# A change to a kernel

A Trainium2 kernel in raw Bass. Each change is traced through the code before it is run; then its result is given, and at the end why.

## The inputs

From the reference program:

~~~python
kernel_name = 'mk_gnn_preln_d1_gnn_r64_40eea1'
~~~

The reference program's inputs, by name, type and shape:

~~~text
x: float32 [100000, 128]
src: int32 [25000]
dst: int32 [25000]
edge_attr_64: float32 [25000, 64]
L0_gnn_msg_w1: float32 [192, 128]
L0_gnn_msg_b1: float32 [128]
L0_gnn_msg_w2: float32 [128, 128]
L0_gnn_msg_b2: float32 [128]
L0_gnn_upd_w1: float32 [256, 128]
L0_gnn_upd_b1: float32 [128]
L0_gnn_upd_w2: float32 [128, 128]
L0_gnn_upd_b2: float32 [128]
~~~

## The kernel

This version passes the check below. Parts that the changes do not touch are left out, as marked.

~~~python
import concourse.bass as bass
from concourse import mybir
from concourse.alu_op_type import AluOpType as ALU
from contextlib import ExitStack
def bass_preln_gnn(
    nc: bass.Bass,
    x: bass.AP,
    src: bass.AP,
    dst: bass.AP,
    edge_attr: bass.AP,
    msg_w1: bass.AP,
    msg_b1: bass.AP,
    msg_w2: bass.AP,
    msg_b2: bass.AP,
    upd_w1: bass.AP,
    upd_b1: bass.AP,
    upd_w2: bass.AP,
    upd_b2: bass.AP,
    out: bass.AP,
):
    f32 = mybir.dt.float32
    bf16 = mybir.dt.bfloat16
    i32 = mybir.dt.int32
    ACT = mybir.ActivationFunctionType
    AX = mybir.AxisListType
    NODES, D = x.shape
    EDGES, DE = edge_attr.shape
    EPS = 1e-5
    P = 128
    T = 16
    GN = P * T
    C = 4
    GE = P * C
    Q = T // 4
    G = -(-NODES // GN)
    LAST = G - 1
    R = 4
    QV = 2
    TV = 9
    AHEAD = 2
    assert 2 * DE == P and C == 4 and T == 16 and 8 < TV < 12
    assert G == -(-EDGES // GE) and LAST % R == 0
    NODE_LAST = NODES - GN
    EDGE_LAST = EDGES - GE
    CARRY_LAST = EDGE_LAST - 1 - (LAST - 1) * GE
    FAR = 1 << 20
    SQD = float(D) ** 0.5
    NT = T + 2 * C
    NB = 65
    FIRST = 2 * AHEAD * C
    STEPS = 8 + 2 + 4 * 4
    LN = 12
    NE = 6
    SB = 10
    SW = EDGES // SB
    HALVES = (SW // 2, SW // 4, SW // 20, SW // 100, SW // 500, 1)
    FLAT = 4 * SW + (4 + SB) * GE + 2
    assert SW * SB == EDGES
    ctx = ExitStack()
    with ctx:
        def sb(name, shape, dt=f32):
            return ctx.enter_context(nc.sbuf_tensor(name, shape, dt))
        def ps(name):
            return ctx.enter_context(nc.psum_tensor(name, [P, 512], f32))
        def sem(name):
            return ctx.enter_context(nc.semaphore(name))
        mask_dram = nc.dram_tensor("mask_dram", [G, GE], bf16, kind="Internal").ap()
        src_sorted = nc.dram_tensor("src_sorted", [EDGES, 1], i32, kind="Internal").ap()
        dst_sorted = nc.dram_tensor("dst_sorted", [EDGES, 1], i32, kind="Internal").ap()
        erow_dram = nc.dram_tensor("erow_dram", [G * GE, D], f32, kind="Internal").ap()
        attr_sorted = nc.dram_tensor("attr_sorted", [EDGES, DE], f32, kind="Internal").ap()
# ... lines 72 to 86 left out
        xin = [sb(f"xin{s}", [P, T, D]) for s in range(R)]
        y = [sb(f"y{s}", [P, T, D]) for s in range(2)]
        hT = [sb(f"hT{s}", [D, 512]) for s in range(2)]
        uT = [sb(f"uT{q}", [D, 4, P]) for q in range(Q)]
# ... lines 91 to 107 left out
        DEXT = FLAT - GE - 2
        dext = flat[0:G, DEXT:DEXT + GE + 2].bitcast(i32)
        d_prev, d_cur, d_next = dext[:, 0:GE], dext[:, 1:GE + 1], dext[:, 2:GE + 2]
        srow = ueT[0:G, :, :].rearrange("g c p -> g (c p)").bitcast(i32)
        gidx = sb("gidx", [G, 1], i32)
        bound = sb("bound", [G, 1])
        lastg = sb("lastg", [G, 1])
# ... lines 115 to 118 left out
        bad_sum = sb("bad_sum", [G, 2])
        mrow = sb("mrow", [G, GE], bf16)
        in_idx, out_idx = sb("in_idx", [P, G, 2, C], i32), sb("out_idx", [P, G, C], i32)
        starts = sb("starts", [P, G, C])
        first_idx = sb("first_idx", [P, 2, AHEAD, C], i32)
        row_idx = sb("row_idx", [P, G, C], i32)
        o_idx = sb("o_idx", [P, C], i32)
        rank_col, src_col, dst_col = (o_idx[0:G, n:n + 1] for n in range(3))
        skip = sb("skip", [P, 1])
# ... lines 128 to 130 left out
        bO = [ps("bO0"), ps("bO1")]
        bM, bE = ps("bM"), ps("bE")
        late_ps = bE[:, C * G:C * G + 1]
        s_x = [sem(f"s_x{s}") for s in range(R)]
        s_ea = [sem(f"s_ea{s}") for s in range(2)]
        s_mask = [sem(f"s_mask{s}") for s in range(2)]
        s_src = [sem(f"s_src{s}") for s in range(R)]
# ... lines 138 to 143 left out
        s_idc, s_bad = sem("s_idc"), sem("s_bad")
        s_sorted_keys = sem("s_sorted_keys")
        s_flag_ps, s_flag = sem("s_flag_ps"), sem("s_flag")
        s_mrow, s_idf, s_idx_ps, s_idx = sem("s_mrow"), sem("s_idf"), sem("s_idx_ps"), sem("s_idx")
# ... lines 148 to 154 left out
        v_seed, a_seed = sem("v_seed"), sem("a_seed")
        s_c2 = sem("s_c2")
        p_hT, p_ea, p_hs, p_hd = sem("p_hT"), sem("p_ea"), sem("p_hs"), sem("p_hd")
        p_pre, p_z, p_m, p_out, p_oute = (sem(n) for n in ("p_pre", "p_z", "p_m", "p_out", "p_oute"))
        a_hT, a_ea, a_hs, a_hd, a_u, a_z, a_ue = (sem(n) for n in ("a_hT", "a_ea", "a_hs", "a_hd", "a_u", "a_z", "a_ue"))
        v_run, v_out, v_oute = sem("v_run"), sem("v_out"), sem("v_oute")
# ... lines 161 to 163 left out
        s_wv, s_xs0 = sem("s_wv"), sem("s_xs0")
        s_ends, s_ends_ps, s_starts = sem("s_ends"), sem("s_ends_ps"), sem("s_starts")
        s_firsts, s_firsts_ps = sem("s_firsts"), sem("s_firsts_ps")
        s_base, s_in_idx, s_late_ps, s_late_flag = sem("s_base"), sem("s_in_idx"), sem("s_late_ps"), sem("s_late_flag")
# ... lines 168 to 170 left out
        s_skip, s_oi = sem("s_skip"), sem("s_oi")
# ... lines 172 to 180 left out
        sf, df, wf, same_next, bad, first = (part[:, n, :] for n in range(6))
        def wait(eng, s, count):
            if not (isinstance(count, int) and count <= 0):
                eng.wait_ge(s, count)
        def filled(i, k, slots):
            return (R // slots) * i + k // slots + 1
        def landed(g):
            return 2 * C * 16 * (g // R + 1) - (C * 16 if g % R == 0 else 0)
        def node_rows(t, base):
            return t[bass.ds(base, GN), :].rearrange("(p t) d -> p t d", t=T)
        def attr_rows(t, base):
            return t[bass.ds(base, GE), :].rearrange("(c p) d -> p c d", c=C)
        def col(v):
            return v.rearrange("(n a) -> n a", a=1)
        WV_LOADS, W_LOADS = 5 * 16, 8 * 16
        c2_quad = c2_rows.rearrange("p (a d) -> p a d", a=1).to_broadcast([P, 4, D])
        def quad_of(bank):
            return bank[:, :].rearrange("p (a d) -> p a d", a=4)
        block = ctx.enter_context(nc.Block())
        @block.sync
        def _(sp):
            def load_x(base, s):
                sp.dma_start(xin[s][:, :, :], node_rows(x, base)).then_inc(s_x[s], 16)
            def load_keys(d):
                for a, b in ((1, 33), (33, LAST)):
                    mid = bass.AP(tensor=d.tensor, offset=d.offset + a * GE - 1, ap=[[GE, b - a], [1, GE + 2]])
                    sp.dma_start(dext[a:b, :], mid).then_inc(s_dext, 16)
                sp.dma_start(dext[0:1, 1:GE + 2], d[0:GE + 1].rearrange("(a n) -> a n", a=1)).then_inc(s_dext, 16)
                sp.dma_start(dext[LAST:G, 0:GE + 1], d[EDGE_LAST - 1:EDGES].rearrange("(a n) -> a n", a=1)).then_inc(s_dext, 16)
            def load_src(v):
                sp.dma_start(srow[0:LAST, :], v[0:LAST * GE].rearrange("(g n) -> g n", n=GE)).then_inc(s_srow, 16)
                sp.dma_start(srow[LAST:G, :], v[EDGE_LAST:EDGES].rearrange("(g n) -> g n", n=GE)).then_inc(s_srow, 16)
            for n, d in enumerate((src, dst)):
                sp.dma_start(raw[n * AHEAD * C:(n + 1) * AHEAD * C, :],
                             d[0:AHEAD * GE].rearrange("(m p) -> m p", p=P)).then_inc(s_raw, 16)
            sp.wait_ge(s_fill, 2)
            load_keys(dst)
            load_src(src)
            sp.wait_ge(v_init, 2)
            for t, v in ((W1b[0][0:DE, :], msg_w1[D:D + DE, :]), (W1b[1][DE:P, :], msg_w1[D:D + DE, :]), (b1[:, :], col(msg_b1))):
                sp.dma_start(t, v).then_inc(s_w, 16)
            sp.wait_ge(s_flag, 1)
            unsorted = sp.value_load(flags[0:1, 0:1])
            with sp.If(unsorted != 0):
                for b in range(SB):
                    if b:
                        sp.wait_ge(r_step[b - 1], STEPS * GE + 1)
                    sp.dma_start(dst_blk, dst[b * SW:(b + 1) * SW].partition_broadcast(G)).then_inc(r_blk, 16)
                sp.wait_ge(r_rank, 1)
                def attr_column(c):
                    rest = edge_attr[0:LAST * GE, :].rearrange("(g n) d -> g n d", n=GE)[:, c, :]
                    sp.dma_start(attr_row[0:LAST, :], rest).then_inc(r_row, 16)
                    sp.dma_start(attr_row[LAST:G, :], edge_attr[bass.ds(c + EDGE_LAST, 1), :]).then_inc(r_row, 16)
# ... lines 234 to 248 left out
            def load_mask(g, s):
                m = mask_dram[bass.ds(g, 1), :].rearrange("a n -> (a n)")
                sp.dma_start(mask[s][:, :], m.partition_broadcast(P)).then_inc(s_mask[s], 16)
            def load_attr(base, s):
                with sp.If(unsorted != 0):
                    sp.dma_start(ea[s][:, :, :], attr_rows(attr_sorted, base)).then_inc(s_ea[s], 16)
                with sp.If(unsorted == 0):
                    sp.dma_start(ea[s][:, :, :], attr_rows(edge_attr, base)).then_inc(s_ea[s], 16)
            load_attr(0, 0)
            load_x(GN, 1)
            load_attr(GE, 1)
            load_x(2 * GN, 2)
            sp.wait_ge(s_mrow, 1)
            sp.dma_start(mask_dram, mrow[:, :]).then_inc(s_mstore, 16)
            sp.wait_ge(s_mstore, 16)
            load_mask(0, 0)
            load_mask(1, 1)
            def keep_rows(g, s):
                sp.wait_ge(v_oute, g + 1)
                sp.dma_start(erow_dram[bass.ds(g * GE, GE), :].rearrange("(p c) d -> p c d", c=C),
                             xd[s][:, :, :]).then_inc(s_keep[s], 16)
            def step(i, k):
                g = R * i + k
                static = isinstance(g, int)
                if not static or g > 0:
                    keep_rows(g - 1, (k - 1) % R)
                if not static or g + 3 <= LAST:
# ... lines 276 to 278 left out
                if not static or g + 2 <= LAST:
# ... lines 280 to 282 left out
                    load_attr(EDGE_LAST if static and g + 2 == LAST else (g + 2) * GE, k % 2)
                sp.wait_ge(v_out, Q * (g + 1))
                sp.dma_start(node_rows(out, g * GN), xin[k % R][:, :, :]).then_inc(s_store[k % R], 16)
            def last_step():
                k = LAST % R
                last_before = (LAST - 1) % R
                keep_rows(LAST - 1, last_before)
                sp.wait_ge(s_store[last_before], 16 * filled(0, LAST - 1, R))
                for q in range(Q):
                    sp.wait_ge(v_out, Q * LAST + q + 1)
                    sp.dma_start(node_rows(out, NODE_LAST)[:, 4 * q:4 * q + 4, :],
                                 xin[k][:, 4 * q:4 * q + 4, :]).then_inc(s_store[k], 16)
            for k in range(R):
                step(0, k)
# ... lines 297 to 306 left out
        def _(pool):
            def carry_wait(n=0):
                pool.tensor_tensor(out=pad[:, n:n + 1], in0=ident[0:1, 0:1], in1=ident[0:1, 0:1], op=ALU.add)
            pool.memset(dext[:, 0:1], -1).then_inc(s_fill, 1)
            pool.memset(dext[:, GE + 1:GE + 2], FAR).then_inc(s_fill, 1)
            pool.iota(gidx[:, :], pattern=[[0, 1]], base=0, channel_multiplier=1).then_inc(s_iota, 1)
            pool.memset(b2[:, :], 0.0).then_inc(s_zero, 1)
            pool.memset(ident[:, :], 0.0).then_inc(s_ident, 1)
# ... lines 315 to 319 left out
            def first_gather(n, t, g, landed_sem):
                for c in range(C):
                    pool.indirect_dma_start(t[:, c, :], None, x,
                                            bass.IndirectOffsetOnAxis(first_idx[:, n, g, c:c + 1], 0)).then_inc(landed_sem, 16)
# ... lines 324 to 342 left out
                def every(v):
                    return v.to_broadcast([G, SW])
# ... lines 345 to 409 left out
            def gather(n, t, g):
                for c in range(C):
                    pool.indirect_dma_start(t[:, c, :], None, x,
                                            bass.IndirectOffsetOnAxis(in_idx[:, g, n, c:c + 1], 0)).then_inc(s_src[g % R], 16)
            def scatter(g, table):
                for c in range(C):
                    pool.indirect_dma_start(out, bass.IndirectOffsetOnAxis(table[:, g, c:c + 1], 0), xd[g % R][:, c, :], None,
                                            bounds_check=NODES - 1, oob_is_err=False).then_inc(s_scat[g % R], 16)
            pool.wait_ge(s_in_idx, 2)
            for g in range(G):
# ... lines 420 to 428 left out
                if g == 1:
                    pool.wait_ge(s_idx, 2)
                    pool.wait_ge(s_late_flag, 1)
                    late = pool.value_load(flags[0:1, 1:2])
                if g > 0:
                    pool.wait_ge(v_oute, g)
                    pool.wait_ge(s_store[(g - 1) % R], 16 * ((g - 1) // R + 1))
                    scatter(g - 1, row_idx)
            for k in range(R):
                pool.wait_ge(s_scat[k], 16 * C * (LAST // R))
            with pool.If(late != 0):
# ... lines 440 to 442 left out
                with pool.Fori(0, LAST) as g:
                    pool.tensor_copy(o_idx[:, :], out_idx[:, g, :]).then_inc(s_oi, 1)
                    pool.dma_start(xd[1][:, :, :], erow_dram[bass.ds(g * GE, GE), :].rearrange("(p c) d -> p c d", c=C)).then_inc(s_back, 16)
                    pool.wait_ge(s_back, 16 * (g + 1))
                    pool.wait_ge(s_oi, g + 1)
                    carry_wait()
                    for c in range(C):
                        pool.indirect_dma_start(out, bass.IndirectOffsetOnAxis(o_idx[:, c:c + 1], 0), xd[1][:, c, :], None,
                                                bounds_check=NODES - 1, oob_is_err=False).then_inc(s_late, 16)
                    pool.wait_ge(s_late, 16 * C * (g + 1))
                    carry_wait(1)
            pool.wait_ge(v_oute, G)
            pool.wait_ge(s_store[LAST % R], 16 * (LAST // R + Q))
            scatter(LAST, out_idx)
            pool.wait_ge(s_scat[LAST % R], 16 * C * (LAST // R + 1))
        @block.scalar
        def _(act):
            def relu_scaled(o, i):
                return nc.scalar.activation(o, i, ACT.Relu, scale=SQD)
            def norm_tiles(s, r, js, first=False):
                for j in js:
                    last = nc.scalar.activation(y[s][:, j, :], xin[r][:, j, :], ACT.Identity,
                                                scale=rstd[s][:, j:j + 1], bias=shift[s][:, j:j + 1])
                    if first and j == TV - 1:
                        last.then_inc(s_y, 1)
                    if j == 3 * T // 4 - 1:
                        last.then_inc(s_y2, 1)
                    if j == T - 1:
                        last.then_inc(s_y3, 1)
            def norm_edges(s, r, js):
                for j in js:
                    t, tile, k = (xs[r], ys, j) if j < C else (xd[r], yd, j - C)
                    last = nc.scalar.activation(tile[s][:, k, :], t[:, k, :], ACT.Identity,
                                                scale=rstd[s][:, T + j:T + j + 1], bias=shift[s][:, T + j:T + j + 1])
                    if k == C - 1:
                        last.then_inc(s_ye, 1)
            act.dma_start(xin[0][:, :, :], node_rows(x, 0)).then_inc(s_x[0], 16)
            act.wait_ge(s_zero, 1)
            for t, v in ((W2[:, :], msg_w2), (U1b[:, :], upd_w1[D:2 * D, :]), (b2[:, 0:1], col(msg_b2)), (b2[:, 32:33], col(msg_b2)),
                         (b2[:, 64:65], col(msg_b2))):
                act.dma_start(t, v).then_inc(s_wv, 16)
            for t, v in ((U1a[:, :], upd_w1[0:D, :]), (c1[:, :], col(upd_b1)), (W1a[:, :], msg_w1[0:D, :]),
                         (U2[:, :], upd_w2), (c2[:, 0:D], upd_b2.partition_broadcast(P))):
                act.dma_start(t, v).then_inc(s_w, 16)
            def root(chain, j=slice(0, NT)):
                act.wait_ge(s_ln, LN * chain + 6)
                nc.scalar.activation(st_root[:, j], st_v[:, j], ACT.Sqrt).then_inc(s_root, 1)
            act.wait_ge(s_w2t_ps, 1)
            nc.scalar.activation(W2T[:, :], bM[:, 0:D], ACT.Copy).then_inc(s_w2t, 1)
            act.wait_ge(s_v_ps, 1)
            nc.scalar.activation(V[:, :], bE[:, 0:D], ACT.Copy).then_inc(s_v, 1)
            nc.scalar.activation(c2[0:NB, D:2 * D], bE[0:NB, D:2 * D], ACT.Copy).then_inc(s_v, 1)
            act.wait_ge(s_sorted_keys, 1)
            nc.scalar.activation(sf, srow[:, :], ACT.Copy).then_inc(s_ends, 1)
            nc.scalar.activation(df, d_cur, ACT.Copy).then_inc(s_ends, 1)
            for n in range(2):
                act.wait_ge(s_ends_ps, n + 1)
                nc.scalar.activation(in_idx[:, :, n, :].rearrange("p g c -> p c g"),
                                     bO[n][:, 0:C * G].rearrange("p (c g) -> p c g", c=C), ACT.Copy).then_inc(s_in_idx, 1)
            root(0, slice(0, T + C))
            act.wait_ge(s_v, 2)
            act.wait_ge(s_w, W_LOADS)
            act.wait_ge(s_ln, LN)
            norm_edges(0, 0, range(C))
            act.wait_ge(p_hT, 1)
            relu_scaled(hT[0][:, :], bT[0][:, :]).then_inc(a_hT, 1)
            act.wait_ge(s_y, 2)
            norm_tiles(0, 0, range(T // 2, T - 4), True)
            def evac_u(g, k):
                act.wait_ge(p_pre, Q * g + k + 1)
                nc.scalar.activation(uT[k][:, :, :].rearrange("d c p -> d (c p)"), bP[0][:, :], ACT.Relu,
                                     bias=c1[:, 0:1]).then_inc(a_u, 1)
            def group(i, k):
                g, s = R * i + k, k % 2
                more = not isinstance(g, int) or g < LAST
                act.wait_ge(p_hT, Q * g + 2)
                relu_scaled(hT[1][:, :], bT[1][:, :]).then_inc(a_hT, 1)
                act.wait_ge(p_ea, g + 1)
                nc.scalar.activation(eaT[:, :], bM[:, 0:2 * P], ACT.Copy).then_inc(a_ea, 1)
                if g == 0:
                    root(1, slice(T + C, NT))
                act.wait_ge(p_hs, g + 1)
                relu_scaled(hsT[:, :], bT[0][:, :]).then_inc(a_hs, 1)
                evac_u(g, 0)
                act.wait_ge(p_hT, Q * g + 3)
                relu_scaled(hT[0][:, :], bT[1][:, :]).then_inc(a_hT, 1)
                if g == 0:
                    act.wait_ge(s_ln, 2 * LN)
                    norm_edges(0, 0, range(C, NE))
                norm_edges(s, k % R, range(NE, 2 * C))
                norm_tiles(s, k % R, range(T - 4, T - 3))
                act.wait_ge(p_z, g + 1)
                nc.scalar.activation(zT[:, :], bP[1][:, :], ACT.Relu, bias=b1[:, 0:1]).then_inc(a_z, 1)
                evac_u(g, 1)
                norm_tiles(s, k % R, range(T - 3, T - 2))
                act.wait_ge(p_hd, g + 1)
                relu_scaled(hdT[:, :], bT[0][:, :]).then_inc(a_hd, 1)
                norm_tiles(s, k % R, range(T - 2, T - 1))
                if g > 0:
                    act.wait_ge(v_out, Q * g)
                    nc.scalar.activation(quad_of(bO[1]), c2_quad, ACT.Copy).then_inc(a_seed, 1)
                if more:
                    root(g + 2)
                norm_tiles(s, k % R, range(T - 1, T))
                evac_u(g, 2)
                act.wait_ge(p_hT, Q * g + 4)
                relu_scaled(hT[1][:, :], bT[1][:, :]).then_inc(a_hT, 1)
                act.wait_ge(v_run, g + 1)
                nc.scalar.activation(ueT[:, :, :].rearrange("d c p -> d (c p)"), run[s][:, :], ACT.Relu,
                                     bias=c1[:, 0:1]).then_inc(a_ue, 1)
                if more:
                    act.wait_ge(s_ln, LN * (g + 3))
                    norm_edges(1 - s, (k + 1) % R, range(0, C))
                evac_u(g, 3)
                if more:
                    norm_edges(1 - s, (k + 1) % R, range(C, NE))
                    act.wait_ge(p_hT, Q * g + 5)
                    relu_scaled(hT[0][:, :], bT[0][:, :]).then_inc(a_hT, 1)
                    norm_tiles(1 - s, (k + 1) % R, range(TV, T - 4))
# ... lines 562 to 564 left out
        def _(dve):
# ... lines 566 to 574 left out
            def stats(r, js):
                for j in js:
                    t, k = (xin[r], j) if j < T else (xs[r], j - T) if j < T + C else (xd[r], j - T - C)
                    last = nc.vector.bn_stats(st[:, j, :], t[:, k, :])
                return last
            dve.wait_ge(s_dext, 64)
            dve.wait_ge(s_fill, 2)
            nc.vector.tensor_tensor(out=bad, in0=d_cur, in1=d_next, op=ALU.is_gt).then_inc(s_idc, 1)
            dve.wait_ge(s_idc, 1)
            nc.vector.reduce_sum(bad_sum[:, 0:1], bad, axis=AX.X).then_inc(s_bad, 1)
            dve.wait_ge(s_flag_ps, 1)
            nc.vector.tensor_copy(flags[0:1, 0:1], bE[0:1, 0:1]).then_inc(s_flag, 1)
            V_ = nc.vector
            dve.wait_ge(s_iota, 1)
            V_.tensor_scalar(base_row[:, :], gidx[:, :], float(GE), float(EDGE_LAST), ALU.mult, ALU.min).then_inc(s_base, 1)
            def ln_variance(chain, s, j=slice(0, NT)):
                n = LN * chain
                dve.wait_ge(s_tiles_stats, 2 * chain if chain else 1)
                V_.tensor_tensor(out=st_dif[:, j], in0=st[:, j, 1], in1=st[:, j, 4], op=ALU.subtract).then_inc(s_ln, 1)
                V_.scalar_tensor_tensor(out=st_q[:, j], in0=st[:, j, 2], scalar=float(D) * EPS, in1=st[:, j, 5],
                                        op0=ALU.add, op1=ALU.add).then_inc(s_ln, 1)
                V_.tensor_tensor(out=st_sum[:, j], in0=st[:, j, 1], in1=st[:, j, 4], op=ALU.add).then_inc(s_ln, 1)
                dve.wait_ge(s_ln, n + 1)
                V_.tensor_tensor(out=st_dd[:, j], in0=st_dif[:, j], in1=st_dif[:, j], op=ALU.mult).then_inc(s_ln, 1)
                dve.wait_ge(s_ln, n + 3)
                V_.tensor_scalar(mean[s][:, j], st_sum[:, j], 0.5, None, ALU.mult).then_inc(s_ln, 1)
                dve.wait_ge(s_ln, n + 4)
                V_.scalar_tensor_tensor(out=st_v[:, j], in0=st_dd[:, j], scalar=float(D) / 4, in1=st_q[:, j],
                                        op0=ALU.mult, op1=ALU.add).then_inc(s_ln, 1)
            def ln_inverse(chain, j=slice(0, NT)):
                dve.wait_ge(s_root, chain + 1)
                V_.reciprocal(st_r[:, j], st_root[:, j]).then_inc(s_ln, 1)
            def ln_newton1(chain, j=slice(0, NT)):
                dve.wait_ge(s_ln, LN * chain + 7)
                V_.scalar_tensor_tensor(out=st_dd[:, j], in0=st_r[:, j], scalar=-0.5, in1=st_r[:, j],
                                        op0=ALU.mult, op1=ALU.mult).then_inc(s_ln, 1)
            def ln_newton2(chain, j=slice(0, NT)):
                dve.wait_ge(s_ln, LN * chain + 8)
                V_.tensor_tensor(out=st_q[:, j], in0=st_dd[:, j], in1=st_v[:, j], op=ALU.mult).then_inc(s_ln, 1)
            def ln_rstd(chain, s, j=slice(0, NT), steps=1):
                dve.wait_ge(s_ln, LN * chain + 9)
                V_.scalar_tensor_tensor(out=rstd[s][:, j], in0=st_q[:, j], scalar=1.5, in1=st_r[:, j],
                                        op0=ALU.add, op1=ALU.mult).then_inc(s_ln, steps)
            def ln_starts(chain, s, g):
                dve.wait_ge(s_ln, LN * chain + 10)
                o = rstd[s][:, T + C:NT]
                V_.tensor_tensor(out=o, in0=o, in1=starts[:, g, :] if isinstance(g, int) else
                                 starts[:, bass.ds(g, 1), :].rearrange("p a c -> p (a c)"), op=ALU.mult).then_inc(s_ln, 1)
            def ln_shift(chain, s, j=slice(0, NT)):
                dve.wait_ge(s_ln, LN * chain + 11)
                V_.scalar_tensor_tensor(out=shift[s][:, j], in0=mean[s][:, j], scalar=-1.0, in1=rstd[s][:, j],
                                        op0=ALU.mult, op1=ALU.mult).then_inc(s_ln, 1)
            def seed(g, q):
                dve.wait_ge(v_out, Q * g + q - 1)
                V_.tensor_copy(quad_of(bO[q % 2]), c2_quad).then_inc(v_seed, 1)
            def norm_tile(s, r, k):
                return V_.tensor_scalar(y[s][:, k, :], xin[r][:, k, :], mean[s][:, k:k + 1], rstd[s][:, k:k + 1],
                                        ALU.subtract, ALU.mult)
            def norm(g, r, q, start=None):
                s = r % 2
                start = 4 * q if start is None else start
                for k in range(start, min(4 * q + 4, TV)):
                    last = norm_tile(s, r, k)
                last.then_inc(s_y, 1)
            dve.wait_ge(s_x[0], 16)
            stats(0, range(T))
            dve.wait_ge(s_sorted_keys, 1)
            V_.tensor_tensor(out=first, in0=d_cur, in1=d_prev, op=ALU.not_equal).then_inc(s_firsts, 1)
            dve.wait_ge(s_gathered, 1)
            dve.wait_ge(s_xs0, C * 16)
            stats(0, range(T, T + C)).then_inc(s_tiles_stats, 1)
            src_tiles = slice(0, T + C)
            ln_variance(0, 0, src_tiles)
            ln_inverse(0, src_tiles)
            ln_newton1(0, src_tiles)
            ln_newton2(0, src_tiles)
            ln_rstd(0, 0, src_tiles, 2)
            ln_shift(0, 0, src_tiles)
            dve.wait_ge(s_ln, LN - 1)
            norm(0, 0, 0)
            norm(0, 0, 1)
            V_.tensor_tensor(out=mrow[:, :], in0=d_cur, in1=d_prev, op=ALU.is_equal).then_inc(s_mrow, 1)
            dve.wait_ge(s_firsts_ps, 1)
            V_.tensor_copy(starts[:, :, :].rearrange("p g c -> p c g"),
                           bE[:, 0:C * G].rearrange("p (c g) -> p c g", c=C)).then_inc(s_starts, 1)
            dve.wait_ge(s_src[0], landed(0))
            dst_tiles = slice(T + C, NT)
            stats(0, range(T + C, NT)).then_inc(s_tiles_stats, 1)
            ln_variance(1, 0, dst_tiles)
            ln_inverse(1, dst_tiles)
            ln_newton1(1, dst_tiles)
            ln_newton2(1, dst_tiles)
            ln_rstd(1, 0, dst_tiles)
            dve.wait_ge(s_starts, 1)
            ln_starts(1, 0, 0)
            ln_shift(1, 0, dst_tiles)
# ... lines 671 to 675 left out
            dve.wait_ge(s_c2, 2)
            V_.tensor_copy(c2_mid[:, :], c2_rest[:, :]).then_inc(s_c2, 1)
            dve.wait_ge(s_c2, 3)
            V_.tensor_tensor(out=c2_rest2[:, :], in0=c2_rest[:, :], in1=c2_mid[:, :], op=ALU.subtract).then_inc(s_c2, 1)
            dve.wait_ge(v_init, 4)
            V_.tensor_copy(bias_parts[0:1, :], c2_hi[0:1, :]).then_inc(s_c2, 1)
            V_.tensor_copy(bias_parts[32:33, :], c2_mid[32:33, :]).then_inc(s_c2, 1)
            dve.wait_ge(s_c2, 4)
            V_.tensor_copy(bias_parts[64:65, :], c2_rest2[64:65, :]).then_inc(s_c2, 1)
            def end_rows():
                V_.tensor_tensor(out=same_next, in0=d_cur, in1=d_next, op=ALU.is_equal).then_inc(s_idc, 1)
                V_.tensor_scalar(bound[:, :], gidx[:, :], float(GN), float(GN), ALU.mult, ALU.add).then_inc(s_idc, 1)
                V_.tensor_scalar(lastg[:, :], gidx[:, :], float(LAST), float(FAR), ALU.is_equal, ALU.mult).then_inc(s_idc, 1)
                dve.wait_ge(s_idc, 4)
                V_.tensor_scalar(bound[:, :], bound[:, :], float(NODE_LAST), lastg[:, 0:1], ALU.min, ALU.add).then_inc(s_idc, 1)
                dve.wait_ge(s_ends, 2)
                V_.scalar_tensor_tensor(out=wf, in0=same_next, scalar=float(FAR), in1=df,
                                        op0=ALU.mult, op1=ALU.add).then_inc(s_idf, 1)
                dve.wait_ge(s_idc, 5)
                V_.tensor_scalar(bad, df, bound[:, 0:1], None, ALU.is_ge).then_inc(s_idc, 1)
                dve.wait_ge(s_idc, 6)
                V_.reduce_sum(bad_sum[:, 1:2], bad, axis=AX.X).then_inc(s_bad, 1)
            def scatter_tables():
                dve.wait_ge(s_idx_ps, 1)
                V_.tensor_copy(out_idx[:, :, :].rearrange("p g c -> p c g"),
                               bE[:, 0:C * G].rearrange("p (c g) -> p c g", c=C)).then_inc(s_idx, 1)
                dve.wait_ge(s_late_ps, 1)
                V_.tensor_copy(flags[0:1, 1:2], late_ps[0:1, :]).then_inc(s_late_flag, 1)
                V_.tensor_scalar(skip[:, :], late_ps, 1.0, float(FAR), ALU.min, ALU.mult).then_inc(s_skip, 1)
                dve.wait_ge(s_skip, 1)
                V_.tensor_scalar(row_idx[:, :, :].rearrange("p g c -> p c g"),
                                 bE[:, 0:C * G].rearrange("p (c g) -> p c g", c=C), skip[:, 0:1], None, ALU.add).then_inc(s_idx, 1)
            def add_out(g, r, q):
                dve.wait_ge(p_out, Q * g + q + 1)
                if q >= 2:
                    dve.wait_ge((s_y2, s_y3)[q - 2], g + 1)
                o = xin[r][:, 4 * q:4 * q + 4, :].rearrange("p t d -> p (t d)")
                V_.tensor_tensor(out=o, in0=bO[q % 2][:, :], in1=o, op=ALU.add).then_inc(v_out, 1)
            def group(i, k):
                g, s = R * i + k, k % 2
                more = not isinstance(g, int) or g < LAST
                if more:
                    nxt = (k + 1) % R
                    dve.wait_ge(s_x[nxt], 16 * filled(i, k + 1, R))
                    dve.wait_ge(s_ln, LN * (g + 2))
                    stats(nxt, range(T)).then_inc(s_tiles_stats, 1)
                    dve.wait_ge(s_src[nxt], landed(g + 1))
                    stats(nxt, range(T, NT)).then_inc(s_tiles_stats, 1)
                    wait(dve, s_ye, 2 * g)
                    wait(dve, s_y, (Q - 1) * g)
                    wait(dve, s_y3, g)
                add_out(g, k % R, 0)
                if more:
                    ln_variance(g + 2, 1 - s)
                seed(g, 2)
                dve.wait_ge(p_m, g + 1)
                wait(dve, v_run, g)
                wait(dve, a_ue, g)
                dve.wait_ge(s_mask[s], 16 * filled(i, k, 2))
                last_col = CARRY_LAST if isinstance(g, int) and g == LAST else GE - 1
                V_.tensor_tensor_scan(run[s][:, :], mask[s][:, :], bM[:, :], run[1 - s][:, last_col:last_col + 1],
                                      ALU.mult, ALU.add).then_inc(v_run, 1)
                if more:
                    ln_inverse(g + 2)
                if more:
                    ln_newton1(g + 2)
                    ln_newton2(g + 2)
                if more:
                    ln_rstd(g + 2, 1 - s)
                    wait(dve, p_hT, Q * g)
                    dve.wait_ge(s_ln, LN * (g + 3) - 2)
                    norm_tile(1 - s, (k + 1) % R, 0)
                    ln_starts(g + 2, 1 - s, g + 1)
                    norm_tile(1 - s, (k + 1) % R, 1)
                    ln_shift(g + 2, 1 - s)
                    norm(g + 1, (k + 1) % R, 0, 2)
                add_out(g, k % R, 1)
                seed(g, 3)
                if g == 0:
                    end_rows()
                if g == 1:
                    scatter_tables()
                if more:
                    norm(g + 1, (k + 1) % R, 1)
                    norm(g + 1, (k + 1) % R, 2)
                add_out(g, k % R, 2)
                if not more:
                    add_out(g, k % R, 3)
                dve.wait_ge(p_oute, g + 1)
                o = xd[k % R][:, :, :]
                V_.tensor_tensor(out=o, in0=bE[:, :].rearrange("p (c d) -> p c d", c=C), in1=o, op=ALU.add).then_inc(v_oute, 1)
                if more:
                    add_out(g, k % R, 3)
                    seed(g, 4)
            dve.wait_ge(v_init, 5)
            for g in range(G):
                group(g // R, g % R)
        @block.tensor
        def _(pe):
            mm = nc.tensor.matmul
            pe.wait_ge(s_ident, 3)
            pe.wait_ge(s_rawf, 1)
            nc.tensor.transpose(bT[1][:, 0:FIRST], rawf, ident[0:FIRST, 0:FIRST]).then_inc(s_first_ps, 1)
            pe.wait_ge(s_bad, 1)
            mm(bE[0:1, 0:1], bad_sum[:, 0:1], ones[0:G, 0:1], start=True, stop=True).then_inc(s_flag_ps, 1)
            pe.wait_ge(s_wv, WV_LOADS)
            nc.tensor.transpose(bM[:, 0:D], W2[:, :], ident[:, :]).then_inc(s_w2t_ps, 1)
            pe.wait_ge(s_w2t, 1)
            pe.wait_ge(s_flag, 1)
            mm(bE[:, 0:D], W2T[:, :], U1b[:, :], start=True, stop=True)
            mm(bE[0:NB, D:2 * D], b2[:, :], U1b[:, :], start=True, stop=True).then_inc(s_v_ps, 1)
            def index_columns(t, bank):
                for c in range(C):
                    last = nc.tensor.transpose(bank[:, c * G:(c + 1) * G], t[:, c * P:(c + 1) * P], ident[0:G, 0:G])
                return last
            def transposed(bank, tiles):
                for k, t in enumerate(tiles):
                    last = nc.tensor.transpose(bank[:, k * P:(k + 1) * P], t, ident[:, :])
                return last
            def quarter(s, q):
                return [y[s][:, k, :] for k in range(4 * q, 4 * q + 4)]
            def update(g, k, h):
                pe.wait_ge(a_hT, Q * g + k + 1)
                mm(bP[0][:, :], U1a[:, :], h[:, :], start=True, stop=True).then_inc(p_pre, 1)
            def bias(bank, g):
                if isinstance(g, int) and g == 0:
                    pe.wait_ge(s_c2, 7)
                    pe.wait_ge(v_init, 3)
                mm(bank[:, :].rearrange("p (a d) -> p a d", a=4), ones_b[:, 0:P],
                   c2_parts.rearrange("n (a d) -> n a d", a=1).to_broadcast([P, 4, D]), start=True, stop=False)
            def output(bank, u, seeded=True):
                for c in range(4):
                    last = mm(bank[:, c * D:(c + 1) * D], u[:, c, :], U2[:, :], start=False, stop=c == 3, skip_group_check=seeded)
                return last
            pe.wait_ge(s_ends, 1)
            index_columns(sf, bO[0]).then_inc(s_ends_ps, 1)
            pe.wait_ge(s_ends, 2)
            index_columns(df, bO[1]).then_inc(s_ends_ps, 1)
            pe.wait_ge(s_v, 2)
            pe.wait_ge(s_firsts, 1)
            index_columns(first, bE).then_inc(s_firsts_ps, 1)
            pe.wait_ge(s_y, 1)
            transposed(bT[0], quarter(0, 0)).then_inc(p_hT, 1)
# ... lines 819 to 821 left out
            def group(i, k):
                g, s = R * i + k, k % 2
                more = not isinstance(g, int) or g < LAST
                pe.wait_ge(s_y, (Q - 1) * g + 2)
                wait(pe, a_hT, Q * g)
                transposed(bT[1], quarter(s, 1)).then_inc(p_hT, 1)
                pe.wait_ge(s_ea[s], 16 * filled(i, k, 2))
                wait(pe, v_run, g)
                transposed(bM, [ea[s][:, c:c + 2, :].rearrange("p c d -> p (c d)") for c in range(0, C, 2)]).then_inc(p_ea, 1)
                wait(pe, a_u, Q * g)
                update(g, 0, hT[0])
                pe.wait_ge(s_ye, 2 * g + 1)
# ... lines 834 to 839 left out
                pe.wait_ge(a_ea, g + 1)
                wait(pe, a_z, g)
                for h in range(2):
                    mm(bP[1][:, :].rearrange("d (j h p) -> d j h p", j=2, h=2)[:, :, h, :], W1b[h][:, :],
                       eaT[:, :].rearrange("d (j p) -> d j p", j=2), start=h == 0, stop=False)
                pe.wait_ge(a_hs, g + 1)
                mm(bP[1][:, :], W1a[:, :], hsT[:, :], start=False, stop=True).then_inc(p_z, 1)
                pe.wait_ge(a_u, Q * g + 1)
                update(g, 1, hT[1])
                pe.wait_ge(s_ye, 2 * g + 2)
                transposed(bT[0], [yd[s][:, c, :] for c in range(C)]).then_inc(p_hd, 1)
                if g == 0:
                    bias(bO[0], g)
                    bias(bO[1], g)
                wait(pe, v_seed, 3 * g)
                output(bO[0], uT[0], g > 0).then_inc(p_out, 1)
                if isinstance(g, int) and g == 0:
                    pe.wait_ge(s_c2, 7)
                mm(bM[:, :], vb_parts, ones_b[:, :], start=True, stop=False)
                pe.wait_ge(a_z, g + 1)
                mm(bM[:, :], V[:, :], zT[:, :], start=False, stop=False)
                pe.wait_ge(a_hd, g + 1)
                mm(bM[:, :], U1a[:, :], hdT[:, :], start=False, stop=True).then_inc(p_m, 1)
                pe.wait_ge(a_u, Q * g + 2)
                update(g, 2, hT[0])
                if g == 1:
                    pe.wait_ge(v_oute, 1)
                    pe.wait_ge(s_idf, 1)
                    index_columns(wf, bE).then_inc(s_idx_ps, 1)
                    pe.wait_ge(s_bad, 2)
                    mm(late_ps, ones[0:G, :], bad_sum[:, 1:2], start=True, stop=True).then_inc(s_late_ps, 1)
                pe.wait_ge(s_y3, g + 1)
                transposed(bT[1], quarter(s, 3)).then_inc(p_hT, 1)
                wait(pe, a_seed, g)
                output(bO[1], uT[1], g > 0).then_inc(p_out, 1)
                pe.wait_ge(v_seed, 3 * g + 1)
                pe.wait_ge(a_u, Q * g + 3)
                update(g, 3, hT[1])
                output(bO[0], uT[2]).then_inc(p_out, 1)
                if more:
                    pe.wait_ge(s_y, (Q - 1) * g + 4)
                    transposed(bT[0], quarter(1 - s, 0)).then_inc(p_hT, 1)
                def update_edges():
                    wait(pe, v_oute, g)
                    if g == 0:
                        pe.wait_ge(s_starts, 1)
                    if g == 1:
                        pe.wait_ge(s_idx, 2)
                        pe.wait_ge(s_late_flag, 1)
                    bias(bE, g)
                    pe.wait_ge(a_ue, g + 1)
                    output(bE, ueT, False).then_inc(p_oute, 1)
                if more:
                    update_edges()
                pe.wait_ge(v_seed, 3 * g + 2)
                pe.wait_ge(a_u, Q * g + 4)
                output(bO[1], uT[3]).then_inc(p_out, 1)
                if not more:
                    update_edges()
            for g in range(G):
                group(g // R, g % R)
_INS = ['x', 'src', 'dst', 'edge_attr_64', 'L0_gnn_msg_w1', 'L0_gnn_msg_b1', 'L0_gnn_msg_w2', 'L0_gnn_msg_b2',
        'L0_gnn_upd_w1', 'L0_gnn_upd_b1', 'L0_gnn_upd_w2', 'L0_gnn_upd_b2']
def kernel(**inputs):
    import numpy as _np
    import concourse.bacc as _bacc
# ... lines 906 to 909 left out
    for name in _INS:
        a = _np.ascontiguousarray(inputs[name])
        arrays[f"in_{name}_dram"] = a
        args.append(nc.dram_tensor(f"in_{name}_dram", a.shape, _mybir.dt.from_np(a.dtype), kind="ExternalInput").ap())
    x = arrays["in_x_dram"]
    args.append(nc.dram_tensor("out_dram", x.shape, _mybir.dt.from_np(x.dtype), kind="ExternalOutput").ap())
# ... lines 916 to 919 left out
~~~

## The check

Each version is built for the chip and then run in the instruction-level simulator with its race detector on. The run must end, and the outputs must be finite and agree with the reference within bounds. A version can fail by a data race, a semaphore race, a deadlock, NaN or inf, wrong values, a read of memory that it has not written, or a refusal by the build. The simulator fills memory that was never written with NaN and refuses most reads of bytes that still belong to an earlier tile. The race detector takes semaphore waits and drains, with what follows from them, as order. Queue order serves between TensorE's matmuls and transposes, except in the row-tile case below; on another engine it does not order a compute instruction's write after an earlier compute instruction's read, whatever the distance. It also counts as data races, when nothing orders them, two engines on one PSUM bank and 32-partition quadrant, reads included; two matmuls from different row tiles of one tiling mode into one bank and quadrant; and two Pool instructions in which different Q7 cores both read or both write the same 16 partitions, the cores being counted from each operand's start partition. A wait on an engine's compute instruction covers its earlier compute instructions. Most reads of SBUF or PSUM bytes last written under another tensor's name are refused, padding included.

## Change 1, to the kernel above

~~~diff
--- before.py
+++ after.py
@@ -215,6 +215,7 @@
                              d[0:AHEAD * GE].rearrange("(m p) -> m p", p=P)).then_inc(s_raw, 16)
             sp.wait_ge(s_fill, 2)
             load_keys(dst)
+            load_x(0, 0)
             load_src(src)
             sp.wait_ge(v_init, 2)
             for t, v in ((W1b[0][0:DE, :], msg_w1[D:D + DE, :]), (W1b[1][DE:P, :], msg_w1[D:D + DE, :]), (b1[:, :], col(msg_b1))):
@@ -255,14 +256,16 @@
                 with sp.If(unsorted == 0):
                     sp.dma_start(ea[s][:, :, :], attr_rows(edge_attr, base)).then_inc(s_ea[s], 16)
             load_attr(0, 0)
-            load_x(GN, 1)
             load_attr(GE, 1)
-            load_x(2 * GN, 2)
             sp.wait_ge(s_mrow, 1)
             sp.dma_start(mask_dram, mrow[:, :]).then_inc(s_mstore, 16)
+            sp.wait_ge(s_xs0, C * 16)
+            load_x(GN, 1)
             sp.wait_ge(s_mstore, 16)
             load_mask(0, 0)
             load_mask(1, 1)
+            sp.wait_ge(s_src[0], landed(0))
+            load_x(2 * GN, 2)
             def keep_rows(g, s):
                 sp.wait_ge(v_oute, g + 1)
                 sp.dma_start(erow_dram[bass.ds(g * GE, GE), :].rearrange("(p c) d -> p c d", c=C),
@@ -476,7 +479,6 @@
                                                 scale=rstd[s][:, T + j:T + j + 1], bias=shift[s][:, T + j:T + j + 1])
                     if k == C - 1:
                         last.then_inc(s_ye, 1)
-            act.dma_start(xin[0][:, :, :], node_rows(x, 0)).then_inc(s_x[0], 16)
             act.wait_ge(s_zero, 1)
             for t, v in ((W2[:, :], msg_w2), (U1b[:, :], upd_w1[D:2 * D, :]), (b2[:, 0:1], col(msg_b2)), (b2[:, 32:33], col(msg_b2)),
                          (b2[:, 64:65], col(msg_b2))):
@@ -499,6 +501,8 @@
                 act.wait_ge(s_ends_ps, n + 1)
                 nc.scalar.activation(in_idx[:, :, n, :].rearrange("p g c -> p c g"),
                                      bO[n][:, 0:C * G].rearrange("p (c g) -> p c g", c=C), ACT.Copy).then_inc(s_in_idx, 1)
+            act.wait_ge(s_firsts, 1)
+            nc.scalar.activation(mrow[:, :], first, ACT.Copy, scale=-1.0, bias=1.0).then_inc(s_mrow, 1)
             root(0, slice(0, T + C))
             act.wait_ge(s_v, 2)
             act.wait_ge(s_w, W_LOADS)
@@ -541,10 +545,18 @@
                 if g > 0:
                     act.wait_ge(v_out, Q * g)
                     nc.scalar.activation(quad_of(bO[1]), c2_quad, ACT.Copy).then_inc(a_seed, 1)
-                if more:
-                    root(g + 2)
                 norm_tiles(s, k % R, range(T - 1, T))
                 evac_u(g, 2)
+                if more:
+                    root(g + 2)
+                if g == 0:
+                    act.wait_ge(s_idx_ps, 1)
+                    nc.scalar.activation(out_idx[:, :, :].rearrange("p g c -> p c g"),
+                                         bE[:, 0:C * G].rearrange("p (c g) -> p c g", c=C), ACT.Copy).then_inc(s_idx, 1)
+                    act.wait_ge(s_skip, 1)
+                    nc.scalar.activation(row_idx[:, :, :].rearrange("p g c -> p c g"),
+                                         bE[:, 0:C * G].rearrange("p (c g) -> p c g", c=C), ACT.Identity,
+                                         bias=skip[:, 0:1]).then_inc(s_idx, 1)
                 act.wait_ge(p_hT, Q * g + 4)
                 relu_scaled(hT[1][:, :], bT[1][:, :]).then_inc(a_hT, 1)
                 act.wait_ge(v_run, g + 1)
@@ -653,7 +665,6 @@
             dve.wait_ge(s_ln, LN - 1)
             norm(0, 0, 0)
             norm(0, 0, 1)
-            V_.tensor_tensor(out=mrow[:, :], in0=d_cur, in1=d_prev, op=ALU.is_equal).then_inc(s_mrow, 1)
             dve.wait_ge(s_firsts_ps, 1)
             V_.tensor_copy(starts[:, :, :].rearrange("p g c -> p c g"),
                            bE[:, 0:C * G].rearrange("p (c g) -> p c g", c=C)).then_inc(s_starts, 1)
@@ -682,29 +693,20 @@
             V_.tensor_copy(bias_parts[32:33, :], c2_mid[32:33, :]).then_inc(s_c2, 1)
             dve.wait_ge(s_c2, 4)
             V_.tensor_copy(bias_parts[64:65, :], c2_rest2[64:65, :]).then_inc(s_c2, 1)
-            def end_rows():
-                V_.tensor_tensor(out=same_next, in0=d_cur, in1=d_next, op=ALU.is_equal).then_inc(s_idc, 1)
-                V_.tensor_scalar(bound[:, :], gidx[:, :], float(GN), float(GN), ALU.mult, ALU.add).then_inc(s_idc, 1)
-                V_.tensor_scalar(lastg[:, :], gidx[:, :], float(LAST), float(FAR), ALU.is_equal, ALU.mult).then_inc(s_idc, 1)
-                dve.wait_ge(s_idc, 4)
-                V_.tensor_scalar(bound[:, :], bound[:, :], float(NODE_LAST), lastg[:, 0:1], ALU.min, ALU.add).then_inc(s_idc, 1)
-                dve.wait_ge(s_ends, 2)
-                V_.scalar_tensor_tensor(out=wf, in0=same_next, scalar=float(FAR), in1=df,
-                                        op0=ALU.mult, op1=ALU.add).then_inc(s_idf, 1)
-                dve.wait_ge(s_idc, 5)
-                V_.tensor_scalar(bad, df, bound[:, 0:1], None, ALU.is_ge).then_inc(s_idc, 1)
-                dve.wait_ge(s_idc, 6)
-                V_.reduce_sum(bad_sum[:, 1:2], bad, axis=AX.X).then_inc(s_bad, 1)
-            def scatter_tables():
-                dve.wait_ge(s_idx_ps, 1)
-                V_.tensor_copy(out_idx[:, :, :].rearrange("p g c -> p c g"),
-                               bE[:, 0:C * G].rearrange("p (c g) -> p c g", c=C)).then_inc(s_idx, 1)
+            V_.tensor_tensor(out=same_next, in0=d_cur, in1=d_next, op=ALU.is_equal).then_inc(s_idc, 1)
+            V_.tensor_scalar(bound[:, :], gidx[:, :], float(GN), float(GN), ALU.mult, ALU.add).then_inc(s_idc, 1)
+            V_.tensor_scalar(lastg[:, :], gidx[:, :], float(LAST), float(FAR), ALU.is_equal, ALU.mult).then_inc(s_idc, 1)
+            dve.wait_ge(s_idc, 4)
+            V_.tensor_scalar(bound[:, :], bound[:, :], float(NODE_LAST), lastg[:, 0:1], ALU.min, ALU.add).then_inc(s_idc, 1)
+            dve.wait_ge(s_ends, 2)
+            V_.scalar_tensor_tensor(out=wf, in0=same_next, scalar=float(FAR), in1=df,
+                                    op0=ALU.mult, op1=ALU.add).then_inc(s_idf, 1)
+            dve.wait_ge(s_idc, 5)
+            V_.tensor_scalar(bad_sum[:, 1:2], d_cur[:, GE - 1:GE], bound[:, 0:1], None, ALU.is_ge).then_inc(s_bad, 1)
+            def late_rows():
                 dve.wait_ge(s_late_ps, 1)
+                V_.tensor_scalar(skip[:, :], late_ps, 1.0, float(FAR), ALU.min, ALU.mult).then_inc(s_skip, 1)
                 V_.tensor_copy(flags[0:1, 1:2], late_ps[0:1, :]).then_inc(s_late_flag, 1)
-                V_.tensor_scalar(skip[:, :], late_ps, 1.0, float(FAR), ALU.min, ALU.mult).then_inc(s_skip, 1)
-                dve.wait_ge(s_skip, 1)
-                V_.tensor_scalar(row_idx[:, :, :].rearrange("p g c -> p c g"),
-                                 bE[:, 0:C * G].rearrange("p (c g) -> p c g", c=C), skip[:, 0:1], None, ALU.add).then_inc(s_idx, 1)
             def add_out(g, r, q):
                 dve.wait_ge(p_out, Q * g + q + 1)
                 if q >= 2:
@@ -727,7 +729,6 @@
                 add_out(g, k % R, 0)
                 if more:
                     ln_variance(g + 2, 1 - s)
-                seed(g, 2)
                 dve.wait_ge(p_m, g + 1)
                 wait(dve, v_run, g)
                 wait(dve, a_ue, g)
@@ -735,6 +736,8 @@
                 last_col = CARRY_LAST if isinstance(g, int) and g == LAST else GE - 1
                 V_.tensor_tensor_scan(run[s][:, :], mask[s][:, :], bM[:, :], run[1 - s][:, last_col:last_col + 1],
                                       ALU.mult, ALU.add).then_inc(v_run, 1)
+                if g == 0:
+                    late_rows()
                 if more:
                     ln_inverse(g + 2)
                 if more:
@@ -750,11 +753,6 @@
                     ln_shift(g + 2, 1 - s)
                     norm(g + 1, (k + 1) % R, 0, 2)
                 add_out(g, k % R, 1)
-                seed(g, 3)
-                if g == 0:
-                    end_rows()
-                if g == 1:
-                    scatter_tables()
                 if more:
                     norm(g + 1, (k + 1) % R, 1)
                     norm(g + 1, (k + 1) % R, 2)
@@ -766,7 +764,7 @@
                 V_.tensor_tensor(out=o, in0=bE[:, :].rearrange("p (c d) -> p c d", c=C), in1=o, op=ALU.add).then_inc(v_oute, 1)
                 if more:
                     add_out(g, k % R, 3)
-                    seed(g, 4)
+                    seed(g + 1, 0)
             dve.wait_ge(v_init, 5)
             for g in range(G):
                 group(g // R, g % R)
@@ -851,7 +849,7 @@
                 if g == 0:
                     bias(bO[0], g)
                     bias(bO[1], g)
-                wait(pe, v_seed, 3 * g)
+                wait(pe, v_seed, g)
                 output(bO[0], uT[0], g > 0).then_inc(p_out, 1)
                 if isinstance(g, int) and g == 0:
                     pe.wait_ge(s_c2, 7)
@@ -862,8 +860,8 @@
                 mm(bM[:, :], U1a[:, :], hdT[:, :], start=False, stop=True).then_inc(p_m, 1)
                 pe.wait_ge(a_u, Q * g + 2)
                 update(g, 2, hT[0])
-                if g == 1:
-                    pe.wait_ge(v_oute, 1)
+                if g == 0:
+                    pe.wait_ge(s_starts, 1)
                     pe.wait_ge(s_idf, 1)
                     index_columns(wf, bE).then_inc(s_idx_ps, 1)
                     pe.wait_ge(s_bad, 2)
@@ -872,18 +870,17 @@
                 transposed(bT[1], quarter(s, 3)).then_inc(p_hT, 1)
                 wait(pe, a_seed, g)
                 output(bO[1], uT[1], g > 0).then_inc(p_out, 1)
-                pe.wait_ge(v_seed, 3 * g + 1)
+                pe.wait_ge(v_out, Q * g + 1)
+                bias(bO[0], g)
                 pe.wait_ge(a_u, Q * g + 3)
                 update(g, 3, hT[1])
-                output(bO[0], uT[2]).then_inc(p_out, 1)
+                output(bO[0], uT[2], False).then_inc(p_out, 1)
                 if more:
                     pe.wait_ge(s_y, (Q - 1) * g + 4)
                     transposed(bT[0], quarter(1 - s, 0)).then_inc(p_hT, 1)
                 def update_edges():
                     wait(pe, v_oute, g)
                     if g == 0:
-                        pe.wait_ge(s_starts, 1)
-                    if g == 1:
                         pe.wait_ge(s_idx, 2)
                         pe.wait_ge(s_late_flag, 1)
                     bias(bE, g)
@@ -891,9 +888,10 @@
                     output(bE, ueT, False).then_inc(p_oute, 1)
                 if more:
                     update_edges()
-                pe.wait_ge(v_seed, 3 * g + 2)
+                pe.wait_ge(v_out, Q * g + 2)
+                bias(bO[1], g)
                 pe.wait_ge(a_u, Q * g + 4)
-                output(bO[1], uT[3]).then_inc(p_out, 1)
+                output(bO[1], uT[3], False).then_inc(p_out, 1)
                 if not more:
                     update_edges()
             for g in range(G):
~~~

### Trace

1. The hunks, in diff order.
 - sync: `load_x(0, 0)` now comes after `load_keys(dst)` (xin[0], s_x[0]).
 - sync: `load_x(GN, 1)` moves behind `s_xs0 >= C * 16`, and `load_x(2 * GN, 2)` behind `s_src[0] >= landed(0)`.
 - scalar: its own xin[0] load is removed.
 - scalar: a new activation writes mrow from `first` (s_firsts, s_mrow).
 - scalar group: `root(g + 2)` moves after `evac_u(g, 2)`. At g == 0 ScalarE now writes out_idx and row_idx from bank bE (s_idx_ps, s_skip, s_idx).
 - vector: the mrow instruction goes. The end-row work moves ahead of the groups, with bad_sum taken from one column. `late_rows` reads late_ps in bE and writes skip and flags.
 - vector group: seeds for q = 2 and 3 go, `seed(g + 1, 0)` stays, and `late_rows` runs after the scan at g == 0.
 - tensor: the v_seed wait becomes g, index_columns(wf) and the late matmul move to g == 0, and `bias(bO[..], g)` replaces the two seeds.

2. xin[0] load. The only increment of s_x[0] for the first fill is now sync's 16, and vector does `dve.wait_ge(s_x[0], 16)` before `stats(0, range(T))`. ScalarE's first read of xin[0] follows `act.wait_ge(s_ln, LN)`, which rests on vector instructions after that wait. Closed.

3. Can the later loads of slots 1 and 2 hang? s_xs0 reaches 4*16 = 64 from the first gathers, and vector waits for the same 64. landed(0) = 2*4*16 - 64 = 64, also waited for by vector before group 0. Slot 1 is issued before the s_src wait, and both mask loads are too. Part of the Pool loop is left out; the printed lines show no Pool wait needing slot 2 before gather 0. Closed on the printed lines.

4. mrow. `first` is 1 where d_cur differs from d_prev, so `-1 * first + 1` equals the old is_equal. Scale and bias are immediates, for which the ACTIVATE affine form provides. s_firsts comes from the vector instruction that writes `first`; the mrow store waits for s_mrow. Closed.

5. End rows. s_idc counts: bad 1, same_next 2, bound 3, lastg 4, `wait_ge(s_idc, 4)`, clamped bound 5, `wait_ge(s_idc, 5)`. bad_sum[:, 1:2] compares the last key of each group; with sorted keys this is nonzero exactly when some key reaches the bound. Later use takes only zero versus nonzero, or min with 1, so the smaller count does not matter. wf reads df after `s_ends >= 2`. Closed.

6. Seeds. bO[0] for q = 0 of group g+1: `seed(g + 1, 0)` waits v_out >= 4(g+1) - 1, so 3 for g = 0, which is add_out q = 2, the last reader of bO[0]. The tensor side waits v_seed >= g: 0 at g = 0, 1 at g = 1, LAST at the end, with one increment per group that has a successor. The seeded output uses start=False; the preceding bias matmul with start=True covered all 512 columns, so has_written bits stand set and the seed is accumulated onto. For q = 2, `v_out >= 4g + 1` precedes `bias(bO[0], g)`; for q = 3, `v_out >= 4g + 2` precedes `bias(bO[1], g)`. Both match the last readers. Closed.

7. Does group 0 deadlock? Tensor reaches the late matmul after update(0, 2), needing a_u 2, s_starts, s_idf and s_bad 2, all issued before the vector groups or by earlier ScalarE steps. Vector's `late_rows` then passes s_late_ps. ScalarE passes p_pre 3, then root(2) with s_ln 2*12+6 = 30 from ln_variance ahead of the scan, then s_idx_ps, then s_skip. Tensor's update(0, 3) needs a_hT 4, which ScalarE issues after these. No cycle.

8. Is bank bE held by one engine at a time in group 0? bE is [P, 512] fp32, 2048 bytes, one bank; `late_ps = bE[:, C * G:C * G + 1]` lies in it. Tensor runs `index_columns(wf, bE).then_inc(s_idx_ps, 1)`, then `pe.wait_ge(s_bad, 2)` and the late matmul into late_ps over all 128 partitions. ScalarE runs `act.wait_ge(s_idx_ps, 1)` and at once reads bE[:, 0:C*G] for out_idx. Its earlier waits are p_pre 3, before the index transposes, and s_ln 30, from a vector instruction before `late_rows`. Neither covers the late matmul, and tensor does not wait for the ScalarE read. In the old code the read came after `add_out(g, k % R, 1)`, whose p_out wait at 4g + 2 lies behind the late matmul on the tensor queue; that cover is gone. So a TensorE write and a ScalarE read meet in one bank and all four quadrants, unordered. Different columns do not help: the Trainium skill on PSUM says collisions go by bank and quadrant, not by address.

9. Vector against ScalarE in the same bank. Vector waits s_late_ps and reads late_ps for skip while the out_idx read may still run: vector has no wait on s_idx. Next, skip increments s_skip, and vector goes on with `V_.tensor_copy(flags[0:1, 1:2], late_ps[0:1, :])`, reading quadrant 0 of bE. ScalarE, released by `act.wait_ge(s_skip, 1)`, reads bE over all partitions for row_idx. The flag copy comes after the s_skip increment, so that wait does not cover it, and vector waits for nothing from ScalarE there. Two reads by different engines of one bank and quadrant count; the PSUM page includes reads against reads.

10. Later use of bE: update_edges at g == 0 waits s_idx 2 and s_late_flag 1 before `bias(bE, g)`, so the next tensor write is ordered after every reader. That closes only the end of the window, not the overlaps in steps 8 and 9.

11. Weighing. Loads, mask, seeds, counts and group 0 progress all hold. Three unordered pairs on bank bE remain: late matmul with the out_idx read, skip read with the out_idx read, and flag copy with the row_idx read. The lack of order is in the wait graph, on every schedule, whether or not the accesses overlap in time. Values would likely be right in a plain simulation, since the columns are disjoint, so the race detector is expected to stop this version with a PSUM bank conflict in group 0.

Verdict before the run: it fails with a data race (chance of passing: 4 in 100).

### Result

The version failed with a data race.

~~~text
PsumBankConflict: PSUM bank conflict (core 0): Activation READ(bE) and the earlier DVE READ(bE) both use PSUM bank 7, partitions 0-31, and nothing orders them: the earlier instruction is DVE instruction #115 and engine Activation is only synchronized with DVE instructions through #112.
Prior Instruction I-6559 : DVE TensorCopy out=[dt.int32@flags_set+1:[[2, 1], [1, 1]]] in=[dt.float32@bE_set+196:[[512, 1], [1, 1]]]  update:S[s_late_flag]++1
Current Instruction I-4172 : ACT Activation wait:S[s_idx_ps]>=1 out=[dt.int32@out_idx_set:[[196, 128], [1, 4], [4, 49]]] in=[dt.float32@bE_set:[[512, 128], [1, 196]], 0, 1, 0] func=ActivationFunctionType.Copy  update:S[s_idx]++1
~~~

## Trying a fix

Steps 8 and 9 already found the fault. The message shows step 9's vector side: DVE instruction #115, the flag copy adding to `s_late_flag`, against the Activation read that waits only for `s_idx_ps` >= 1, in bE, bank 7, partitions 0-31. DVE order reaches only #112. This repair orders that first read behind the late matmul and both vector reads.

~~~diff
--- before.py
+++ after.py
@@ -552,4 +552,5 @@
                 if g == 0:
                     act.wait_ge(s_idx_ps, 1)
+                    act.wait_ge(s_late_flag, 1)
                     nc.scalar.activation(out_idx[:, :, :].rearrange("p g c -> p c g"),
                                          bE[:, 0:C * G].rearrange("p (c g) -> p c g", c=C), ACT.Copy).then_inc(s_idx, 1)
~~~

The flag copy is the last vector read in `late_rows` and follows the wait for `s_late_ps`, so one wait on `s_late_flag` puts the late matmul, the skip read and the flag copy before both ScalarE reads. No cycle appears: `late_rows` needs the scan, whose ScalarE inputs are issued earlier, and the late matmul, which needs nothing later. No count changes. The moved loads, early tables and replaced seeds could still hide a second fault, partly in left-out lines. Chance of passing: 82 in 100.

The patched version passed the check.

The pass confirms in the simulator that the added wait leaves no conflict on bE that the check finds and brings no deadlock; the patched version was not run on a chip. The patch cures the fault: it orders real accesses to one bank. It gives up the overlap of the out_idx copy with the late matmul and VectorE's two late_ps reads. The moved loads were not tested alone.

## Why change 1 failed

The rule comes from the check's text: two engines on one PSUM bank and 32-partition quadrant need an order between them, reads included, whichever columns they use.

The old kernel ran the out_idx, flag, skip and row_idx reads all on VectorE, so no two engines could meet among those reads.

A run on a chip could go wrong: the Trainium skill's PSUM page measures a ScalarE read with a VectorE read on one bank and quadrant as a `PSUM_COLLISION` with wrong data when they overlap. Whether they overlap here is not run.

The trace in hindsight. The forecast was right. Steps 8 and 9 decided it, and both hold.

Step 11 is false: "Three unordered pairs on bank bE remain". There are four: late matmul with out_idx read, skip read with out_idx read, flag copy with out_idx read, and flag copy with row_idx read. The trace omitted the third, which is the one reported, though step 9's reasoning covers it.

The patched version orders all four. Its pass also supports steps 2 to 7 in the simulator, since the patch leaves the lines of steps 2 to 6 alone and, in step 7, only adds a ScalarE wait for `s_late_flag`. Step 3 rested partly on left-out Pool lines.

To carry over. When reads of one PSUM bank move from a single engine to two, list every access to that bank, including small flag reads in other columns, and check that the waits, with what follows from them, order each cross-engine pair that meets in a 32-partition quadrant.
